# A change to a kernel

A Trainium2 kernel in raw Bass. Each change is traced through the code before it is run; then its result is given, and at the end why.

## The inputs

From the reference program:

~~~python
kernel_name = 'mk_conv_preact_d4_conv_nchw128_r2_4c5b57'
~~~

The reference program's inputs, by name, type and shape:

~~~text
x: float32 [16, 64, 32, 32]
L0_conv_W_in: float32 [128, 64]
L0_conv_conv_w: float32 [64, 1, 4]
L0_conv_conv_b: float32 [64]
L0_conv_W_xproj: float32 [8, 64]
L0_conv_W_dt: float32 [64, 4]
L0_conv_b_dt: float32 [64]
L0_conv_A_log: float32 [64, 2]
L0_conv_D_param: float32 [64]
L0_conv_W_out: float32 [64, 64]
L0_conv_ln_g: float32 [64]
L0_conv_ln_b: float32 [64]
L1_conv_gamma: float32 [64]
L1_conv_beta: float32 [64]
L1_conv_w_lbp: float32 [64, 64, 3, 3]
L1_conv_w_1x1: float32 [64, 64, 1, 1]
L1_conv_b_1x1: float32 [64]
L2_conv_w1: float32 [32, 64]
L2_conv_b1: float32 [32]
L2_conv_a1: float32 []
L2_conv_w2: float32 [32, 64]
L2_conv_b2: float32 [32]
L2_conv_a2: float32 []
L2_conv_wa: float32 [64, 64]
L2_conv_ba: float32 [64]
L2_conv_aa: float32 []
L3_conv_theta_s: float32 [64, 2]
L3_conv_w_dw: float32 [64]
L3_conv_w_pw: float32 [64, 64]
~~~

## The kernel

This version passes the check below. Parts that the changes do not touch are left out, as marked.

~~~python
import numpy as np
import concourse.bass as bass
from concourse import mybir
from concourse.alu_op_type import AluOpType as ALU
from contextlib import ExitStack
F32 = mybir.dt.float32
F32R = mybir.dt.float32r
BF16 = mybir.dt.bfloat16
ACT = mybir.ActivationFunctionType
AX = mybir.AxisListType
P = 128
IMAGES, C, HH, WW = 16, 64, 32, 32
L = HH * WW
HALF = L // 2
PAIRS = IMAGES // 2
# ... lines 16 to 20 left out
PW = WW + 2
# ... lines 22 to 40 left out
NPACK = _at
# ... lines 42 to 44 left out
    def link(self, ins):
        self.k += 1
        ins.then_inc(self.sem, 1)
        self.eng.wait_ge(self.sem, self.base + self.k)
# ... lines 49 to 55 left out
def need(eng, sem, value):
    if not (isinstance(value, int) and value <= 0):
        eng.wait_ge(sem, value)
# ... lines 59 to 62 left out
def build(nc, x, pack, out):
    with ExitStack() as ctx:
        def sb(name, shape, dt=F32):
            return ctx.enter_context(nc.sbuf_tensor(name, shape, dt))
        X = sb("X", [P, PAIRS, L])
        W = sb("W", [P, NPACK])
# ... lines 69 to 75 stand in the diff
        MB = sb("MB", [P, 2, CHUNKS, 2], BF16)
        IB = sb("IB", [P, P], BF16)
        PS = ctx.enter_context(nc.psum_tensor("PS", [P, 8, HALF], F32))
        def mat(name, w=P):
            return W[:, OFF[name]:OFF[name] + w]
        def col(name, n=P):
            return W[0:n, OFF[name]:OFF[name] + 1]
        def bank(n):
            return PS[:, n, :]
        def two(n):
            return PS[:, n:n + 2, :].rearrange("p a b -> p (a b)")
# ... lines 87 to 94 left out
        at = [0]
# ... lines 96 to 113 left out
        SB = small(PAIRS)
        TB = small(PAIRS)
# ... lines 116 to 127 left out
        ONE = small(1)
        XS = RA
        ZS = RB[:, 0:PAIRS * L].rearrange("p (a n) -> p a n", a=PAIRS)
        TMP = RB[:, PAIRS * L:2 * PAIRS * L]
        G = [TMP[:, b * L:(b + 1) * L] for b in range(2)]
        AC = [TMP[:, (2 + b) * L:(3 + b) * L] for b in range(2)]
        def temp(n):
            k = [2 * n, 2 * n + 1]
            return [TMP[:, i * HALF:(i + 1) * HALF] if i < 16 else EX[:, (i - 16) * HALF:(i - 15) * HALF]
# ... lines 137 to 141 left out
        tB = list(zip(temp(5), temp(6)))
        tAB, tBB = [[TMP[:, k * L:(k + 2) * L].rearrange("p (j h m) -> p j h m", j=STATE, h=2)[:, :, h, :]
                     for h in range(2)] for k in (3, 5)]
# ... lines 145 to 155 stand in the diff
            return u[:, 1:HH + 1, 1:WW + 1]
        def stack(b, par, e):
            k = 2 * par + e
            k += 4 * ((b + 2) % 3)
            return R[:, k * L:(k + 1) * L]
        G3 = RA
        SLOTS = 4
        PT = [[RB[:, (2 * n + par) * L:(2 * n + par + 1) * L] for par in range(2)] for n in range(SLOTS)]
        SA = [[t[:, par * L:(par + 1) * L] for par in range(2)]
              for t in (RB[:, 8 * L:10 * L], RB[:, 10 * L:12 * L], EX)]
        V = [v.rearrange("p (c m) -> p c m", c=CHUNKS)
             for v in (RA[:, 4, :], RB[:, 12 * L:13 * L], RB[:, 13 * L:14 * L])]
        GB = [RB[:, 14 * L:15 * L], RA[:, 5, :], RA[:, 6, :]]
# ... lines 169 to 179 stand in the diff
        CG = 16
        D = RB[:, 0:PAIRS * L].rearrange("p (c g) -> p c g", c=C)
        AM = [[RB[:, PAIRS * L + (2 * n + a) * CG * P:PAIRS * L + (2 * n + a + 1) * CG * P]
               .rearrange("p (c m) -> p c m", c=CG) for a in range(2)] for n in range(2)]
        D1 = [EX[:, i * HALF:(i + 1) * HALF] for i in range(2)]
        HAT = [EX[:, i * HALF:(i + 1) * HALF].rearrange("p (c y) -> p c y", c=CG) for i in range(4)]
        HATV = W[:, OFF["e12"]:OFF["e12"] + HALF].rearrange("p (c y) -> p c y", c=CG)
        HATP = W[:, OFF["bc0"]:OFF["bc0"] + HALF].rearrange("p (c y) -> p c y", c=CG)
# ... lines 188 to 199 stand in the diff
            g3_dve g3_act hat_done hat_pool am_zero am_dve am_act tr_mm tr_act tr_dve s1_mm s1_copied s2_mm s2_copied
            bk_mm bk_act bk_dve pw_mm res_done stored""".split()
        s = {n: ctx.enter_context(nc.semaphore(n)) for n in names}
# ... lines 203 to 206 left out
        def transposed_out(copy, n):
            q, xb = divmod(n, 8)
            src = bank(2 + n % 4).rearrange("p (x a c) -> p x a c", x=4, a=2)
            dst = D.rearrange("p c (q a x) -> p q x a c", q=2, a=2)[:, q, 4 * xb:4 * xb + 4]
            for a in range(2):
                last = copy(dst[:, :, a], src[:, :, a])
            return last
        def back_out(copy, n):
            q, xb = divmod(n, 8)
            src = bank(n % 4).rearrange("p (x b y) -> p x b y", x=4, b=4)
            dst = S3[:, 4 * q:4 * q + 4, :].rearrange("p b (y x) -> p x b y", x=WW)[:, 4 * xb:4 * xb + 4]
            return copy(dst, src)
        @block.sync
        def _(sp):
            for p in range(PAIRS):
                sp.dma_start(X[:, p, :], xd[:, p, :]).then_inc(x_in[p], 16)
# ... lines 223 to 233 stand in the diff
                zh, zl = parts_of(q)
                for src, places in ((zh, ((0, 32), (0, 64))), (zl, ((64,), (32,)))):
                    if src is zl:
                        sp.wait_ge(s["lo_done"], 2 * q + 2)
                    for par in range(2):
                        for e in range(2):
                            for r in places[e]:
                                k = 2 * e + par
# ... lines 242 to 249 stand in the diff
            sp.wait_ge(s["stack_in"], 16 * NMOVES * (PAIRS + 1))
            for p in range(PAIRS - 1):
                sp.wait_ge(s["res_done"], 2 * p + 2)
                sp.dma_start(od[:, p, :], X[:, p, :]).then_inc(s["stored"], 16)
            for h in range(2):
                sp.wait_ge(s["res_done"], 2 * PAIRS - 1 + h)
                sp.dma_start(half(od, PAIRS - 1, h), half(X, PAIRS - 1, h)).then_inc(s["stored"], 16)
            sp.wait_ge(s["stored"], 16 * (PAIRS + 1))
        @block.vector
        def _(v):
            ch = Chain(v, s["dve_step"])
            link = ch.link
            def coefs_stat(lo=0, hi=PAIRS):
                for p in range(lo, hi):
                    i = v.bn_aggr(MV[:, p, :], BST[:, p, :, :].rearrange("p h k -> p (h k)"))
                link(i)
                mean, var = MV[:, lo:hi, 0], MV[:, lo:hi, 1]
                link(v.tensor_tensor(SQ[:, lo:hi], mean, mean, ALU.mult))
                v.tensor_tensor(var, var, SQ[:, lo:hi], ALU.add).then_inc(s["stat_ready"], 1)
            def coefs_var(nth, lo=0, hi=PAIRS):
                v.wait_ge(s["group_mm"], nth + 1)
                link(v.tensor_copy(GS[:, lo:hi].rearrange("p a b -> p (a b)"), PS[:, 7, 0:2 * (hi - lo)]))
                link(v.tensor_tensor(SQ[:, lo:hi], GS[:, lo:hi, 0], GS[:, lo:hi, 0], ALU.mult))
                link(v.tensor_tensor(VAR[:, lo:hi], GS[:, lo:hi, 1], SQ[:, lo:hi], ALU.subtract))
                v.tensor_scalar(VAR[:, lo:hi], VAR[:, lo:hi], EPS, None, ALU.add).then_inc(s["var_ready"], 1)
            def coefs_shift(nth, lo=0, hi=PAIRS):
                v.wait_ge(s["pow_done"], nth + 1)
                v.scalar_tensor_tensor(SH[:, lo:hi], GS[:, lo:hi, 0], -1.0, SC[:, lo:hi], ALU.mult, ALU.mult)\
                    .then_inc(s["coef_ready"], 1)
                v.wait_ge(s["coef_ready"], nth + 1)
            def coefs(nth, lo=0, hi=PAIRS):
                coefs_stat(lo, hi)
                coefs_var(nth, lo, hi)
                coefs_shift(nth, lo, hi)
# ... lines 284 to 332 left out
            v.wait_ge(s["exp_a"], 1)
            link(v.tensor_scalar(ANEG, AEXP, -1.0, None, ALU.mult))
            taps(5, 1)
            v.wait_ge(s["wdt_mm"], 1)
            v.tensor_copy(WDT[:, :], PS[:, 6, 0:P]).then_inc(s["setup_done"], 1)
            taps(6, 0)
            taps(7, 1)
            v.wait_ge(s["packed"], 16)
            link(v.tensor_copy(IB[:, :], mat("ident")))
            for par in range(2):
# ... lines 343 to 347 left out
                if par:
                    i.then_inc(s["wout_done"], 1)
# ... lines 350 to 359 left out
            def inputs(p, h):
# ... lines 361 to 364 left out
                v.tensor_tensor(PS[:, 1:3, :], PS[:, 1:3, :], both, ALU.mult).then_inc(s["b_read"], 1)
            def scan(p, h):
# ... lines 367 to 369 left out
                for j in range(STATE):
                    first = 0.0 if h == 0 else tB[0][j][:, HALF - 1:HALF]
                    i = v.tensor_tensor_scan(tB[h][j], tA[h][j], bank(1 + j), first, ALU.mult, ALU.add)
                i.then_inc(s["scan_done"], 1)
            def outputs(p, h):
# ... lines 375 to 377 left out
                v.tensor_tensor(tAB[h], PS[:, 3:5, :], tBB[h], ALU.mult).then_inc(s["c_read"], 1)
# ... lines 379 to 414 left out
            v.wait_ge(s["sums_done"], 2 * PAIRS)
            link(v.tensor_tensor(MV, XSUM[:, :, 0, :], XSUM[:, :, 1, :], ALU.add))
            v.tensor_scalar(MV, MV, 1.0 / L, None, ALU.mult).then_inc(s["stat_ready"], 1)
# ... lines 418 to 428 left out
            v.tensor_reduce(BS, BM, AX.X, ALU.add).then_inc(s["stat_ready"], 1)
            v.wait_ge(s["group_mm"], BN1 + 1)
            link(v.tensor_copy(BT[:, 0:2], PS[:, 7, 0:2]))
            link(v.tensor_tensor(BT[:, 2:3], BT[:, 0:1], BT[:, 0:1], ALU.mult))
            link(v.tensor_tensor(BT[:, 3:4], BT[:, 1:2], BT[:, 2:3], ALU.subtract))
            v.tensor_scalar(BT[:, 3:4], BT[:, 3:4], EPS, None, ALU.add).then_inc(s["var_ready"], 1)
            v.wait_ge(s["pow_done"], BN1 + 1)
            link(v.tensor_tensor(BT[:, 5:6], BT[:, 4:5], col("gamma"), ALU.mult))
            link(v.tensor_tensor(BT[:, 6:7], BT[:, 5:6], BT[:, 0:1], ALU.mult))
            link(v.tensor_tensor(BT[:, 6:7], col("beta"), BT[:, 6:7], ALU.subtract))
# ... lines 439 to 451 stand in the diff
                v.wait_ge(s["conv_mm"], 2 * p + h + 1)
                v.scalar_tensor_tensor(YF[b][:, q], bank(h), 0.0, GF[b][:, q], ALU.max, ALU.add)\
                    .then_inc(s["y1_done"], 1)
            def add1(p, b):
                for h in range(2):
                    v.wait_ge(s["w1_mm"], 2 * p + h + 1)
                    v.scalar_tensor_tensor(half(X, p, h), bank(4 + h), col("b11"), half(X, p, h),
                                           ALU.add, ALU.add).then_inc(s["x1_done"], 1)
                v.wait_ge(s["x1_done"], 2 * p + 2)
# ... lines 461 to 473 stand in the diff
                need(v, s["lo_done"], 2 * q + h - 1)
                v.scalar_tensor_tensor(EF[h], bank(6 + h), OMA, EQ[h], ALU.mult, ALU.add).then_inc(s["zf_done"], 1)
            def biased(q, c):
                v.wait_ge(s["asm_mm"], 2 * q + c + 1)
                ba = mat("ba").unsqueeze(1).to_broadcast([P, CHUNKS // 2, P])
# ... lines 479 to 491 left out
            def maximum(q, n, h):
                par, tile = divmod(n, CHUNKS)
                v.wait_ge(s["s_mm"], 32 * q + 2 * n + h + 1)
                v.tensor_reduce(MX[:, par, tile, h:h + 1], bank(2 + h), AX.X, ALU.max)\
                    .then_inc(s["s_read"], 1)
            def both_parts(q, par):
                v.wait_ge(s["s_read"], 32 * q + 16 * par + 16)
                need(v, s["mrow_mm"], 4 * q - 2 + 2 * par)
                v.tensor_reduce(MXX[:, par, :, 0], MX[:, par], AX.X, ALU.max)
                link(v.tensor_reduce(MB[:, par, :, 0], MX[:, par], AX.X, ALU.max))
                link(v.tensor_reduce(MXX[:, par, :, 1], MB[:, par, :, 0:1], AX.X, ALU.max, negate=True))
                with nc.allow_low_precision(reason="the second part of a maximum in two bf16 parts"):
                    v.tensor_reduce(MB[:, par, :, 1], MXX[:, par], AX.X, ALU.add).then_inc(s["m_ready"], 1)
# ... lines 505 to 508 left out
            def residual(p, h):
                v.tensor_tensor(half(X, p, h), bank(6 + h), half(X, p, h), ALU.add).then_inc(s["x2_done"], 1)
# ... lines 511 to 516 left out
            def attend(p, b, lead=True, lag=True, v0=9, extra={}):
                for n in range(2 * CHUNKS):
                    if n in extra:
                        extra[n]()
                    if lead:
# ... lines 522 to 534 left out
                        if n == 13:
                            both_parts(p + 1, 0)
                    if n in (4, 5):
                        add_first(p, b, n - 4)
                    if lag:
                        if n in (7, 8):
                            scaled(p - 1, n - 7)
                            residual(p - 1, n - 7)
                        if n in (9, 14):
# ... lines 544 to 581 stand in the diff
                                                 15: lambda: coefs_shift(GN2B, 3, PAIRS)})
            with v.Fori(0, 2) as k:
                ch.enter(k, 3 * 6)
                for c in range(3):
                    attend(3 * k + c + 1, (c + 1) % 3)
                ch.leave(2)
            grid = mat("grid", WW).unsqueeze(1).to_broadcast([P, CG, WW])
            def hat(g, a):
                w = HAT[2 * min(g, 1) + a]
                tv = mat(("thy", "thx")[a], C)[:, g * CG:(g + 1) * CG].unsqueeze(2).to_broadcast([P, CG, WW])
# ... lines 592 to 652 left out
            for n in range(16):
# ... lines 654 to 660 left out
                if n in (5, 6, 9, 10):
                    at = 2 * (n % 4 - 1)
# ... lines 663 to 666 left out
            with v.Fori(0, PAIRS // 2) as k:
                for j in range(4):
                    v.wait_ge(s["pw_mm"], 4 * k + j + 1)
                    v.tensor_tensor(half(X, 2 * k + j // 2, j % 2), bank(4 + j),
                                    half(X, 2 * k + j // 2, j % 2), ALU.add).then_inc(s["res_done"], 1)
        @block.scalar
        def _(a):
# ... lines 674 to 676 left out
            a.wait_ge(s["packed_early"], 16)
            act(AEXP, W[:, OFF["al0"]:OFF["al0"] + STATE], ACT.Exp).then_inc(s["exp_a"], 1)
            a.preload_act_table_set("silu_and_others")
            def first(p, b):
                a.wait_ge(s["xz_mm"], 2 * p + 1)
                need(a, s["silux_done"], p - 1)
                act(AC[b], two(2 * b), ACT.Identity, bias=col("cb"), scale=col("cw3")).then_inc(s["tap_done"], 1)
# ... lines 684 to 688 left out
            def soft_parts(p, h):
# ... lines 690 to 692 left out
                act(tE[h], bank(7), ACT.Abs, bias=col("bdt")).then_inc(s["dta_read"], 1)
                need(a, s["da_done"], n - 1)
                need(a, s["dtx_done"], n - 1)
                act(tM[h], bank(7), ACT.Relu, bias=col("bdt")).then_inc(s["dt_read"], 1)
            def soft(p, h):
                n = 2 * p + h
                a.wait_ge(s["dta_read"], n + 1)
                act(tE[h], tE[h], ACT.Exp, scale=-1.0).then_inc(s["e_done"], 1)
# ... lines 701 to 703 left out
                act(bank(0), tE[h], ACT.Identity, bias=ONE).then_inc(s["u_done"], 1)
# ... lines 705 to 716 left out
            a.wait_ge(s["setup_done"], 1)
# ... lines 718 to 734 left out
            def inverse_sd(p, h):
# ... lines 736 to 739 left out
                act(tR[h], tR[h], ACT.Exp, scale=-0.5).then_inc(s["r_done"], 1)
            def sums0(p, h):
# ... lines 742 to 748 left out
                i.then_inc(s["sums_done"], 1)
# ... lines 750 to 773 left out
            with a.Fori(2, PAIRS - 1) as p:
# ... lines 775 to 778 left out
            turn(PAIRS - 1, 0, lead=False)
            turn(PAIRS - 1, 1, lead=False)
            square(PAIRS - 1, 1)
# ... lines 782 to 800 stand in the diff
                act(EQ[h], bank(6 + h), ACT.Identity, bias=AB, scale=col("a12"))
                act(bank(6 + h), bank(6 + h), ACT.Relu, bias=col("b12")).then_inc(s["z_read"], 1)
            def high_z(q, h):
                if h == 0:
                    need(a, s["stack_in"], 16 * NMOVES * q)
                a.wait_ge(s["zf_done"], 2 * q + h + 1)
                act(parts_of(q)[0][:, h * HALF:(h + 1) * HALF], EF[h], ACT.Copy).then_inc(s["hi_done"], 1)
            def probs(p, n):
                j, par = STEPS[n]
                slot = PT[j % SLOTS][par]
# ... lines 811 to 818 left out
                for h in range(2):
                    a.wait_ge(s["t_mm"], 32 * p + 2 * n + h + 1)
                    act(slot[:, h * HALF:(h + 1) * HALF], bank(4 + h), ACT.Exp).then_inc(s["p_ready"], 1)
            def max_rows(q, b, par):
                for h in range(2):
                    a.wait_ge(s["mrow_mm"], 4 * q + 2 * par + h + 1)
                    act(stack(b, par, 0)[96:98, h * HALF:(h + 1) * HALF], PS[96:98, 6 + h, :],
                        ACT.Copy).then_inc(s["m_copied"], 1)
            def product_out(p, h):
# ... lines 828 to 830 left out
                act(OT[h], bank(h), ACT.Copy).then_inc(s["acc_read"], 1)
            def inverse(p, h):
# ... lines 833 to 836 left out
                act(bank(6 + h), bank(6 + h), ACT.Exp, scale=-1.0).then_inc(s["rec_done"], 1)
            def attend(p, b, lead=True, lag=True):
                for n in range(2 * CHUNKS):
                    if n == 15 and lead:
                        max_rows(p + 1, (b + 1) % 3, 0)
                    probs(p, n)
                    if n == 1:
                        max_rows(p, b, 1)
                    if n in (2, 3) and lead:
                        parts(p + 2, n - 2)
                    if n in (2, 3) and lag:
                        product_out(p - 1, n - 2)
                    if n in (4, 5) and lead:
                        high_z(p + 2, n - 4)
# ... lines 851 to 857 stand in the diff
                    high_z(q, h)
            max_rows(0, 0, 0)
            attend(0, 0, lag=False)
            with a.Fori(0, 2) as k:
                for c in range(3):
                    attend(3 * k + c + 1, (c + 1) % 3)
            attend(PAIRS - 1, 1, lead=False)
            def normed3(p):
                act(G3[:, p, :], X[:, p, :], ACT.Identity, scale=SC[:, p:p + 1], bias=SH[:, p:p + 1])\
                    .then_inc(s["g3_act"], 1)
            a.wait_ge(s["coef_ready"], GN3A + 1)
# ... lines 869 to 876 left out
            def place(g, q):
# ... lines 878 to 881 left out
                act(AM[g % 2][0][r, :, 32 * q:32 * q + 32], HAT[2 * min(g, 1)][r], ACT.Relu,
                    bias=ONE[r] if g >= 2 else 0.0).then_inc(s["am_act"], 1)
            a.wait_ge(s["add_done"], 6 * (PAIRS - 1))
            a.wait_ge(s["add_dve"], 6)
            for n in list(range(8)) + list(range(8, 16, 2)):
                if n == 8:
# ... lines 888 to 891 left out
                    a.wait_ge(s["coef_ready"], GN3B + 1)
# ... lines 893 to 907 left out
        def _(g):
            ch = Chain(g, s["pool_step"])
            link = ch.link
            def power(nth, lo=0, hi=PAIRS):
                g.wait_ge(s["var_ready"], nth + 1)
                if nth == BN1:
                    g.tensor_tensor(BT[:, 4:5], BT[:, 3:4], MHALF[:, 0:1], ALU.pow).then_inc(s["pow_done"], 1)
# ... lines 915 to 921 stand in the diff
                    .then_inc(s["g_ready"], 1)
            def add_bias(p):
                g.wait_ge(s["g_ready"], p + 1)
                g.tensor_scalar(X[:, p, :], X[:, p, :], 1.0, col("lnb"), ALU.mult, ALU.add).then_inc(s["xb_done"], 1)
            power(IN_A, 0, 1)
            g.wait_ge(s["coef_ready"], IN_A + 1)
            normal(0)
            power(IN_B, 1, 3)
            g.wait_ge(s["coef_ready"], IN_B + 1)
# ... lines 931 to 935 left out
            g.wait_ge(s["coef_ready"], IN_C + 1)
# ... lines 937 to 943 left out
            g.wait_ge(s["coef_ready"], IN_D + 1)
            normal(6)
            add_bias(5)
# ... lines 947 to 956 stand in the diff
                g.wait_ge(s["dt_read"], n + 1)
                link(g.tensor_tensor(tM[h], tM[h], tU[h], ALU.add))
                g.tensor_tensor(tM[h], tM[h], tE[h], ALU.subtract).then_inc(s["dt_done"], 1)
# ... lines 960 to 976 left out
            with g.Fori(2, PAIRS) as p:
                ch.enter(p - 2, 4)
                soft(p, 0)
                output(p - 1, 1)
                soft(p, 1)
# ... lines 982 to 1000 stand in the diff
                m = min(q, PAIRS - 1)
                g.tensor_scalar(GB[q % 3], X[:, m, :], SC[:, m:m + 1], SH[:, m:m + 1], ALU.mult, ALU.add)\
                    .then_inc(s["gb_ready"], 1)
            def low_z(q):
                for h in range(2):
# ... lines 1006 to 1008 left out
                    cols = slice(h * HALF, (h + 1) * HALF)
                    zh, zl = parts_of(q)
                    g.tensor_tensor(zl[:, cols], EF[h], zh[:, cols], ALU.subtract).then_inc(s["lo_done"], 1)
            def sums(p):
                for j in range(2, CHUNKS):
# ... lines 1014 to 1023 left out
                    if j == 6 and p == 0:
                        g.wait_ge(s["coef_ready"], GN2B + 1)
                        normed(3)
            def clear(k):
                g.memset(RB[:, k * L:(k + 1) * L], 0.0).then_inc(s["am_zero"], 1)
            def minus(b):
                for par in range(2):
                    g.memset(stack(b, par, 1)[96:98, :].bitcast(F32), -1.0).then_inc(s["minus_done"], 1)
# ... lines 1032 to 1045 stand in the diff
                if 0 < p < PAIRS - 2:
                    normed(p + 3)
                if p == PAIRS - 1:
                    power(GN3A, 0, PAIRS - 2)
# ... lines 1050 to 1070 left out
            for gr in (2, 3):
# ... lines 1072 to 1076 left out
                g.tensor_tensor(HAT[2], HAT[2], HATP, ALU.subtract).then_inc(s["hat_pool"], 1)
                g.wait_ge(s["hat_pool"], gr - 1)
        @block.tensor
        def _(t):
            mm = t.matmul
            def group(nth, lo=0, hi=PAIRS):
                t.wait_ge(s["stat_ready"], nth + 1)
                if nth == BN1:
                    i = mm(PS[:, 7, 0:2], mat("batch"), BS)
                else:
                    i = mm(PS[:, 7, 0:2 * (hi - lo)], mat("pairs"), MV[:, lo:hi].rearrange("p a b -> p (a b)"))
                i.then_inc(s["group_mm"], 1)
# ... lines 1089 to 1101 left out
            t.wait_ge(s["packed_early"], 16)
            group(IN_A, 0, 1)
            t.wait_ge(s["coef_ready"], IN_A + 1)
# ... lines 1105 to 1116 left out
            t.wait_ge(s["packed"], 16)
            mm(PS[:, 6, 0:P], W[0:2 * RANK, OFF["dtl"]:OFF["dtl"] + P],
               W[0:2 * RANK, OFF["dtr"]:OFF["dtr"] + P]).then_inc(s["wdt_mm"], 1)
# ... lines 1120 to 1122 left out
            t.wait_ge(s["setup_done"], 1)
            t.wait_ge(s["silux_done"], 1)
            def dt(p, h):
                n = 2 * p + h
                need(t, s["dt_read"], n)
                mm(bank(7), WDT[:, :], half(XS, p, h)).then_inc(s["dt_mm"], 1)
# ... lines 1129 to 1134 left out
            def project_out(p, h):
# ... lines 1136 to 1138 left out
                mm(bank(5), mat("wout"), tY[h]).then_inc(s["o_mm"], 1)
            def variance(p, h):
# ... lines 1141 to 1143 left out
                mm(bank(6), mat("mean64"), tQ[h]).then_inc(s["v_mm"], 1)
# ... lines 1145 to 1160 left out
            turn(0, 0, lag=False)
            t.wait_ge(s["wout_done"], 1)
            turn(0, 1)
            with t.Fori(1, PAIRS - 1) as p:
                turn(p, 0)
                turn(p, 1)
            turn(PAIRS - 1, 0, lead=False)
            turn(PAIRS - 1, 1, lead=False)
            project_out(PAIRS - 1, 1)
            variance(PAIRS - 1, 1)
# ... lines 1171 to 1200 stand in the diff
                    if isinstance(q, int) and q < 2:
                        need(t, s["v_done"], 2 * q)
                    else:
                        t.wait_ge(s["m_copied"], 4 * q - 4)
                mm(bank(6 + h), mat("e12"), GB[b][:, h * HALF:(h + 1) * HALF]).then_inc(s["z_mm"], 1)
            def values(q, b, h):
                if isinstance(q, int) and q < 2:
                    t.wait_ge(s["zf_done"], 4 * q + 1 + h)
                else:
                    t.wait_ge(s["x2_done"], 2 * q - 3 + h)
                for c in range(CHUNKS // 2):
                    at = h * HALF + c * P
                    i = mm(PS[:, 6 + h, c * P:(c + 1) * P], GB[b][:, at:at + P], mat("wa"))
                i.then_inc(s["asm_mm"], 1)
            def rows(q, b, n, h):
                par, tile = divmod(n, CHUNKS)
                if n == 0 and h == 0:
                    t.wait_ge(s["stack_in"], 16 * NMOVES * q + 16 * NMOVES)
                need(t, s["s_read"], 32 * q + 2 * n + h - 1)
                mm(bank(2 + h), stack(b, par, 0)[0:96, tile * P:(tile + 1) * P],
                   stack(b, par, 1)[0:96, h * HALF:(h + 1) * HALF]).then_inc(s["s_mm"], 1)
            def max_rows(q, par):
                if par == 0:
                    t.wait_ge(s["v_done"], 2 * q + 2)
                t.wait_ge(s["m_ready"], 2 * q + par + 1)
                for h in range(2):
                    if par:
                        t.wait_ge(s["m_copied"], 4 * q + h + 1)
                    for c in range(4):
                        i = mm(PS[96:98, 6 + h, c * P:(c + 1) * P], MB[:, par, 4 * h + c, :], IB[:, :])
                    i.then_inc(s["mrow_mm"], 1)
            def scores(p, b, n):
# ... lines 1233 to 1235 left out
                for h in range(2):
                    need(t, s["p_ready"], 32 * p + 2 * n + h - 1)
                    mm(bank(4 + h), stack(b, par, 1)[0:98, j * P:(j + 1) * P],
                       stack(b, par, 0)[0:98, h * HALF:(h + 1) * HALF]).then_inc(s["t_mm"], 1)
# ... lines 1240 to 1250 left out
            def sums(p, b, h):
# ... lines 1252 to 1259 left out
                else:
                    t.wait_ge(s["zf_done"], 2 * p + 7 + h)
# ... lines 1262 to 1267 left out
            def attend(p, b, lead=True, lag=True, first=False):
                for n in range(2 * CHUNKS):
# ... lines 1270 to 1279 left out
                    if n == 2 and not lead:
                        t.wait_ge(s["m_copied"], 4 * PAIRS)
                        group(GN3A, 0, PAIRS - 2)
                    if n in (2, 3) and lead:
                        operands(p + 2, (b + 2) % 3, n - 2)
                    if n in (5, 6) and lag:
                        sums(p - 1, (b + 2) % 3, n - 5)
                    v0 = 7 if first else 9
                    if n in (v0, v0 + 1) and lead:
                        values(p + 1, (b + 1) % 3, n - v0)
                    if n == 12 and first:
                        t.wait_ge(s["v_done"], 4)
# ... lines 1292 to 1320 stand in the diff
            t.wait_ge(s["minus_done"], 5)
            with t.Fori(0, 2) as k:
                for c in range(3):
                    attend(3 * k + c + 1, (c + 1) % 3)
            attend(PAIRS - 1, 1, lead=False)
# ... lines 1326 to 1331 left out
            for n in range(16):
# ... lines 1333 to 1345 left out
                for c in range(4):
                    xx = 4 * xb + c
                    src = G3[:, 4 * q:4 * q + 4, :].rearrange("p b (y x) -> p x (b y)", x=WW)[:, xx]
# ... lines 1349 to 1378 left out
            for n in range(16):
# ... lines 1380 to 1382 left out
                for c in range(4):
                    xx = 4 * xb + c
                    src = E[:, xx, 2 * q:2 * q + 2, :].rearrange("p a c -> p (a c)")
# ... lines 1386 to 1389 left out
            for j in range(4):
                mm(bank(4 + j), mat("wpw"), half(S3, j // 2, j % 2)).then_inc(s["pw_mm"], 1)
            with t.Fori(1, PAIRS // 2) as k:
                for j in range(4):
                    t.wait_ge(s["res_done"], 4 * k + j - 3)
                    mm(bank(4 + j), mat("wpw"), half(S3, 2 * k + j // 2, j % 2)).then_inc(s["pw_mm"], 1)
def _packed(w):
    pack = np.zeros((P, NPACK + 9 * P), np.float32)
# ... lines 1398 to 1401 left out
    def column(name, v, n=2):
        pack[:n * len(v), OFF[name]] = np.tile(v, n)
# ... lines 1404 to 1412 left out
    pack[:, OFF["ba"]:OFF["ba"] + P] = np.tile(w["L2_conv_ba"], 2)[None]
# ... lines 1414 to 1426 left out
    for name, key in (("cb", "L0_conv_conv_b"), ("bdt", "L0_conv_b_dt"), ("dpar", "L0_conv_D_param"),
                      ("lng", "L0_conv_ln_g"), ("lnb", "L0_conv_ln_b"), ("gamma", "L1_conv_gamma"),
                      ("beta", "L1_conv_beta"), ("b11", "L1_conv_b_1x1"), ("wdw", "L3_conv_w_dw")):
# ... lines 1430 to 1432 left out
    pack[:, OFF["b12"]] = np.concatenate([np.tile(w["L2_conv_b%d" % e], 2) for e in (1, 2)])
# ... lines 1434 to 1443 left out
def kernel(**inputs):
# ... lines 1445 to 1449 left out
    args = [nc.dram_tensor(n, a.shape, F32, kind="ExternalInput").ap() for n, a in arrays.items()]
    args.append(nc.dram_tensor("out", arrays["x"].shape, F32, kind="ExternalOutput").ap())
    build(nc, *args)
    return run_bass_kernel_spmd(nc, [arrays], core_ids=[0]).results[0]["out"]
~~~

## The check

Each version is built for the chip and then run in the instruction-level simulator with its race detector on. The run must end, and the outputs must be finite and agree with the reference within bounds. A version can fail by a data race, a semaphore race, a deadlock, NaN or inf, wrong values, a read of memory that it has not written, or a refusal by the build. The simulator fills memory that was never written with NaN and refuses most reads of bytes that still belong to an earlier tile. The race detector takes semaphore waits and drains, with what follows from them, as order. Queue order serves between TensorE's matmuls and transposes, except in the row-tile case below; on another engine it does not order a compute instruction's write after an earlier compute instruction's read, whatever the distance. It also counts as data races, when nothing orders them, two engines on one PSUM bank and 32-partition quadrant, reads included; two matmuls from different row tiles of one tiling mode into one bank and quadrant; and two Pool instructions in which different Q7 cores both read or both write the same 16 partitions, the cores being counted from each operand's start partition. A wait on an engine's compute instruction covers its earlier compute instructions. Most reads of SBUF or PSUM bytes last written under another tensor's name are refused, padding included.

## Change 1, to the kernel above

~~~diff
--- before.py
+++ after.py
@@ -69,7 +69,8 @@
         RA = sb("RA", [P, PAIRS, L])
         RB = sb("RB", [P, 2 * PAIRS * L])
         R = sb("R", [P, 12 * L], F32R)
-        WS = sb("WS", [P, 2, 9, P], F32R)
+        WS = sb("WS", [P, 2, L], F32R)
+        WC = sb("WC", [P, 9, C])
         WDT = sb("WDT", [P, P])
         SM = sb("SM", [P, 512])
         EX = sb("EX", [P, 2 * L])
@@ -145,11 +146,9 @@
         tQ = temp(7)
         tR = temp(8)
         tY = temp(9)
-        LBP = TMP[:, 4 * L:4 * L + 9 * P]
-        def padded(n):
-            return R[:, n * PW * PW:(n + 1) * PW * PW].rearrange("p (a c) -> p a c", a=PW)
-        UH, UL = [padded(0), padded(1)], [padded(2), padded(3)]
-        UF = [TMP[:, b * L:(b + 1) * L] for b in range(2)]
+        PLANES = RB[:, 0:4 * PW * PW].rearrange("p (n a c) -> p n a c", n=4, a=PW)
+        UA, UB = [PLANES[:, b] for b in range(2)], [PLANES[:, 2 + b] for b in range(2)]
+        OF_A, OF_B = slice(0, C), slice(C, P)
         GF = [TMP[:, (2 + b) * L:(3 + b) * L] for b in range(2)]
         YF = [TMP[:, (4 + b) * L:(5 + b) * L] for b in range(2)]
         def inner(u):
@@ -169,11 +168,15 @@
         OT = [RA[:, 7, 0:HALF], RA[:, 7, HALF:L]]
         EQ, EF = [[RA[:, i, h * HALF:(h + 1) * HALF] for h in range(2)] for i in (0, 2)]
         ZEARLY = [R[:, i * L:(i + 1) * L] for i in (5, 6)]
-        ZLATE = [WS[:, i, :, :].rearrange("p a b -> p (a b)")[:, 0:L] for i in range(2)]
+        ZLATE = [WS[:, i, :] for i in range(2)]
         def parts_of(q):
             return ZEARLY if isinstance(q, int) and q < 2 else ZLATE
-        PER = 27
-        FILLS = {(6, 0): (4, 19), (6, 1): (9, 0), (7, 0): (9, 0), (7, 1): (10, 0)}
+        SLOTS1 = 9
+        FILLS = {5: (3, 7), 6: (0, 12), 7: (0, 13)}
+        def fills_at(p, slot):
+            first, count = FILLS[p]
+            start = sum(c for q, (_, c) in FILLS.items() if q < p)
+            return [start + j for j in range(count) if first + j * (SLOTS1 - first) // count == slot]
         STEPS = [(0, 0), (1, 0), (0, 1), (1, 1)] + [(j, par) for j in range(2, CHUNKS) for par in range(2)]
         LAST = [2, 3] + list(range(5, 2 * CHUNKS, 2))
         NMOVES = 12
@@ -188,12 +191,12 @@
         E = RA.rearrange("p b n -> p (b n)").rearrange("p (x g c) -> p x g c", g=4, c=C)
         S3 = RB[:, 0:PAIRS * L].rearrange("p (b n) -> p b n", b=PAIRS)
         IN_A, IN_B, IN_C, IN_D, GN1, BN1, GN2A, GN2B, GN3A, GN3B = range(10)
-        names = """packed_early packed lbp_in zero_done exp_a wdt_mm wout_done setup_done dve_step act_step pool_step
+        names = """packed_early packed wc_in edges_done exp_a wdt_mm wout_done setup_done dve_step act_step pool_step
             stat_ready group_mm var_ready pow_done coef_ready
             g_ready xb_done xz_mm tap_done taps_done silux_done siluz_done
             dt_mm b_mm c_mm o_mm v_mm e_done dta_read u_done dt_read nd_done ln_done dt_done dtx_done
             b_read da_done scan_done c_read hc_done y_done sq_done r_done normed0 blk0_done sums_done
-            u_ready g1_ready uh_done ul_done conv_mm y1_done w1_mm x1_done
+            g1_ready ua_done ub_done shifted conv_mm y1_done w1_mm x1_done
             minus_done gb_ready z_mm z_read zf_done hi_done lo_done stack_in asm_mm asm_done v_part v_done
             s_mm s_read m_ready
             mrow_mm m_copied t_mm p_ready pv_done first_added add_done add_dve sum_mm ln_sum rec_done acc_read x2_done
@@ -223,11 +226,24 @@
                 if p == 0:
                     sp.dma_start(W[:, NLATE:NPACK], pack[:, NLATE:NPACK]).then_inc(s["packed_early"], 16)
             sp.dma_start(W[:, 0:NLATE], pack[:, 0:NLATE]).then_inc(s["packed"], 16)
-            sp.dma_start(LBP, pack[:, NPACK:NPACK + 9 * P]).then_inc(s["lbp_in"], 16)
+            taps9 = pack[:, NPACK:NPACK + 9 * P].rearrange("p (t m) -> p t m", t=9)
+            low_a, low_b = taps9[OF_A, :, 0:C], taps9[OF_B, :, C:P]
+            sp.dma_start(WC[OF_A, 0:3], low_a[:, 0:3]).then_inc(s["wc_in"], 16)
+            sp.dma_start(WC[OF_B, 0:3], low_b[:, 3:6]).then_inc(s["wc_in"], 16)
+            sp.dma_start(WC[OF_A, 3:6], low_a[:, 3:6]).then_inc(s["wc_in"], 16)
+            sp.dma_start(WC[OF_B, 3:6], low_b[:, 0:3]).then_inc(s["wc_in"], 16)
+            sp.dma_start(WC[OF_A, 6:9], low_a[:, 6:9]).then_inc(s["wc_in"], 16)
+            sp.dma_start(WC[OF_B, 6:9], low_b[:, 6:9]).then_inc(s["wc_in"], 16)
+            def shifts(p):
+                b = p % 2
+                rows = slice(PW, PW * PW)
+                to = slice(0, (PW - 1) * PW)
+                for u, done, src, dst in ((UA, "ua_done", OF_A, OF_B), (UB, "ub_done", OF_B, OF_A)):
+                    flat = u[b].rearrange("p a c -> p (a c)")
+                    sp.wait_ge(s[done], p + 1)
+                    sp.dma_start(flat[dst, to], flat[src, rows]).then_inc(s["shifted"], 16)
             def stacked(q, b):
                 need(sp, s["t_mm"], 32 * q - 64)
-                if isinstance(q, int) and q == 1:
-                    sp.wait_ge(s["conv_mm"], 2 * PAIRS)
                 if isinstance(q, int) and q == 2:
                     sp.wait_ge(s["stack_in"], 32 * NMOVES)
                 sp.wait_ge(s["hi_done"], 2 * q + 2)
@@ -242,8 +258,14 @@
                                 sp.dma_start(stack(b, par, e)[r:r + CR, :].bitcast(F32),
                                              src[k * CR:(k + 1) * CR, :].bitcast(F32))\
                                     .then_inc(s["stack_in"], 16)
-            for q in range(3):
-                stacked(q, q)
+            sp.wait_ge(s["edges_done"], 3)
+            for p in range(6):
+                shifts(p)
+            stacked(0, 0)
+            shifts(6)
+            shifts(7)
+            stacked(1, 1)
+            stacked(2, 2)
             with sp.Fori(1, 3) as k:
                 for c in range(3):
                     stacked(3 * k + c, c)
@@ -439,13 +461,6 @@
             link(v.tensor_scalar(SB, SC, BT[:, 5:6], None, ALU.mult))
             v.tensor_scalar(TB, SH, BT[:, 5:6], BT[:, 6:7], ALU.mult, ALU.add).then_inc(s["coef_ready"], 1)
             v.wait_ge(s["coef_ready"], BN1 + 1)
-            def low(p, b):
-                if isinstance(p, int) and p == 0:
-                    v.wait_ge(s["u_ready"], 1)
-                v.wait_ge(s["uh_done"], p + 1)
-                need(v, s["conv_mm"], 2 * p - 2)
-                v.tensor_tensor(inner(UL[b]), UF[b].rearrange("p (y x) -> p y x", y=HH), inner(UH[b]),
-                                ALU.subtract).then_inc(s["ul_done"], 1)
             def relu(p, b, h):
                 v.wait_ge(s["g1_ready"], p + 1)
                 q = slice(h * HALF, (h + 1) * HALF)
@@ -461,13 +476,6 @@
                 for h in range(2):
                     i = stats(p, h)
                 return i
-            def turn1(p, b, lead=True, lag=True):
-                if lead:
-                    low(p + 1, 1 - b)
-                relu(p, b, 0)
-                relu(p, b, 1)
-                if lag:
-                    return add1(p - 1, 1 - b)
             def operands(q, h):
                 v.wait_ge(s["z_read"], 2 * q + h + 1)
                 need(v, s["hi_done"], 2 * q + h - 1)
@@ -544,38 +552,47 @@
                             end_stats(p - 1, n // 14)
                 if lead:
                     both_parts(p + 1, 1)
-            low(0, 0)
-            turn1(0, 0, lag=False)
-            with v.Fori(0, 2) as k:
-                turn1(2 * k + 1, 1)
-                turn1(2 * k + 2, 0)
-            coefs(GN2A, 0, 3)
-            low(6, 0)
-            relu(5, 1, 0)
+            v.wait_ge(s["edges_done"], 3)
+            v.tensor_scalar(inner(UB[0])[OF_B], X[OF_B, 0, :].rearrange("p (y x) -> p y x", y=HH),
+                            SB[OF_B, 0:1], TB[OF_B, 0:1], ALU.mult, ALU.add).then_inc(s["ub_done"], 1)
+            for p in range(4):
+                if p:
+                    i = add1(p - 1, (p - 1) % 2)
+                if p == 3:
+                    link(i)
+                    coefs_stat(0, 3)
+                relu(p, p % 2, 0)
+                if p == 3:
+                    coefs_var(GN2A, 0, 3)
+                relu(p, p % 2, 1)
+            coefs_shift(GN2A, 0, 3)
+            add1(3, 1)
             for h in range(2):
                 operands(0, h)
-            relu(5, 1, 1)
-            add1(4, 0)
-            low(7, 1)
+            relu(4, 0, 0)
+            relu(4, 0, 1)
             for c in range(2):
                 biased(0, c)
                 negative(0, 0, c)
                 positive(0, 0, c)
-            for h in range(2):
-                operands(1, h)
             at = 0
-            for (p, h), (count, _) in FILLS.items():
-                for n in range(at, at + count):
-                    maximum(0, *divmod(n, 2))
-                    if n == 17:
-                        both_parts(0, 0)
-                at += count
-                if h == 1 and p == 7:
-                    both_parts(0, 1)
-                relu(p, p % 2, h)
-                if h == 1 and p == 6:
-                    add1(5, 1)
-            add1(6, 0)
+            for p in (5, 6, 7):
+                first, count = FILLS[p]
+                add1(p - 1, (p - 1) % 2)
+                for k in range(SLOTS1):
+                    if k == 6:
+                        relu(p, p % 2, 0)
+                    if (p, k) == (6, 5):
+                        operands(1, 0)
+                    if (p, k) == (6, 6):
+                        operands(1, 1)
+                    for n in fills_at(p, k):
+                        maximum(0, *divmod(n, 2))
+                        if n == 17:
+                            both_parts(0, 0)
+                        if n == 31:
+                            both_parts(0, 1)
+                relu(p, p % 2, 1)
             link(add1(7, 1))
             attend(0, 0, lag=False, v0=7, extra={8: lambda: coefs_stat(3, PAIRS),
                                                  13: lambda: coefs_var(GN2B, 3, PAIRS),
@@ -782,19 +799,16 @@
             inverse_sd(PAIRS - 1, 1)
             sums0(PAIRS - 1, 0)
             sums0(PAIRS - 1, 1)
-            def high(p, b):
-                a.wait_ge(s["u_ready"], p + 1)
+            def natural(p, u, of, done):
                 need(a, s["conv_mm"], 2 * p - 2)
-                act(inner(UH[b]), UF[b].rearrange("p (y x) -> p y x", y=HH), ACT.Copy)\
-                    .then_inc(s["uh_done"], 1)
-            a.wait_ge(s["zero_done"], 1)
+                act(inner(u[p % 2])[of], X[of, p, :].rearrange("p (y x) -> p y x", y=HH), ACT.Identity,
+                    scale=SB[of, p:p + 1], bias=TB[of, p:p + 1]).then_inc(s[done], 1)
+            a.wait_ge(s["edges_done"], 3)
             a.wait_ge(s["coef_ready"], BN1 + 1)
-            act(inner(UH[0]), X[:, 0, :].rearrange("p (y x) -> p y x", y=HH), ACT.Identity,
-                scale=SB[:, 0:1], bias=TB[:, 0:1]).then_inc(s["uh_done"], 1)
-            high(1, 1)
-            with a.Fori(1, 3) as k:
-                high(2 * k, 0)
-                high(2 * k + 1, 1)
+            natural(0, UA, OF_A, "ua_done")
+            for p in range(1, 6):
+                natural(p, UA, OF_A, "ua_done")
+                natural(p, UB, OF_B, "ub_done")
             def parts(q, h):
                 a.wait_ge(s["z_mm"], 2 * q + h + 1)
                 need(a, s["zf_done"], 2 * q + h - 1)
@@ -851,7 +865,10 @@
                     if n in (5, 6) and lag:
                         inverse(p - 1, n - 5)
             for q in range(2):
-                high(6 + q, q)
+                if q:
+                    for p in (6, 7):
+                        natural(p, UA, OF_A, "ua_done")
+                        natural(p, UB, OF_B, "ub_done")
                 for h in range(2):
                     parts(q, h)
                 for h in range(2):
@@ -915,7 +932,6 @@
                 else:
                     g.tensor_tensor(SC[:, lo:hi], VAR[:, lo:hi], MHALF[:, lo:hi], ALU.pow)\
                         .then_inc(s["pow_done"], 1)
-            g.memset(R[:, 0:4 * PW * PW].bitcast(F32), 0.0).then_inc(s["zero_done"], 1)
             def normal(p):
                 need(g, s["xz_mm"], 2 * p - 2)
                 g.tensor_scalar(G[p % 2], X[:, p, :], SC[:, p:p + 1], SH[:, p:p + 1], ALU.mult, ALU.add)\
@@ -947,10 +963,6 @@
             normal(7)
             add_bias(6)
             add_bias(7)
-            g.wait_ge(s["lbp_in"], 16)
-            link(g.tensor_copy(WS[:, 0, :, :].rearrange("p a b -> p (a b)"), LBP))
-            link(g.tensor_tensor(WS[:, 1, :, :].rearrange("p a b -> p (a b)"), LBP,
-                                 WS[:, 0, :, :].rearrange("p a b -> p (a b)"), ALU.subtract))
             def soft(p, h):
                 n = 2 * p + h
                 g.wait_ge(s["ln_done"], n + 1)
@@ -982,19 +994,17 @@
                 output(p, 0)
                 ch.leave(PAIRS - 2)
             output(PAIRS - 1, 1)
+            g.wait_ge(s["sums_done"], 10)
+            for edge in (PLANES[:, :, 0, :], PLANES[:, :, PW - 1, :], PLANES[:, :, 1:PW - 1, 0:PW:PW - 1]):
+                g.memset(edge, 0.0).then_inc(s["edges_done"], 1)
             power(GN1)
             power(BN1)
             g.wait_ge(s["coef_ready"], BN1 + 1)
-            def u1(p):
-                need(g, s["ul_done"], p - 1)
-                g.tensor_scalar(UF[p % 2], X[:, p, :], SB[:, p:p + 1], TB[:, p:p + 1], ALU.mult, ALU.add)\
-                    .then_inc(s["u_ready"], 1)
             def g1(p):
                 need(g, s["y1_done"], 2 * p - 2)
                 g.tensor_scalar(GF[p % 2], X[:, p, :], SC[:, p:p + 1], SH[:, p:p + 1], ALU.mult, ALU.add)\
                     .then_inc(s["g1_ready"], 1)
-            for p in range(7):
-                u1(p)
+            for p in range(5):
                 g1(p)
             def normed(q):
                 need(g, s["asm_mm"], 2 * q - 4)
@@ -1032,14 +1042,15 @@
                     need(g, s["minus_done"], 2 * b + par)
             power(GN2A, 0, 3)
             g.wait_ge(s["coef_ready"], GN2A + 1)
-            for q in range(3):
-                normed(q)
-            u1(7)
+            normed(0)
+            g1(5)
+            normed(1)
             low_z(0)
+            normed(2)
+            g1(6)
             g1(7)
             low_z(1)
             g.wait_ge(s["lo_done"], 4)
-            g.wait_ge(s["conv_mm"], 2 * PAIRS)
             minus(1)
             g.wait_ge(s["y1_done"], 2 * PAIRS)
             for p in range(PAIRS):
@@ -1171,30 +1182,47 @@
             group(GN1)
             group(BN1)
             t.wait_ge(s["coef_ready"], BN1 + 1)
-            def conv(p, b, h, extra={}):
-                if h == 0:
-                    t.wait_ge(s["uh_done"], p + 1)
-                need(t, s["y1_done"], 2 * p + h - 1)
-                rows = HH // 2
-                for n in range(PER):
-                    w, u = ((0, UH), (1, UH), (0, UL))[n // 9]
-                    if h == 0 and n == 18:
-                        t.wait_ge(s["ul_done"], p + 1)
-                    y, xx = divmod(n % 9, 3)
-                    for step in extra.get(n, ()):
+            BAND = HH // 2
+            def conv_out(of, h):
+                return PS[of, h, :].rearrange("p (y x) -> p y x", y=BAND)
+            def rows01(p, h, dx):
+                b = p % 2
+                y = slice(h * BAND, (h + 1) * BAND)
+                mm(conv_out(OF_A, h), WC[:, dx, :], UA[b][:, y, dx:dx + WW], start=(h == 0 and dx == 0),
+                   stop=(h == 1 and dx == 2))
+                return mm(conv_out(OF_B, h), WC[:, 3 + dx, :], UB[b][:, y, dx:dx + WW],
+                          start=(h == 0 and dx == 0), stop=(h == 1 and dx == 2))
+            def rows2(p, dx):
+                b = p % 2
+                for of, u in ((OF_A, UA), (OF_B, UB)):
+                    for h in range(2):
+                        k = (OF_A, OF_B)[h]
+                        y = h * BAND + 2 - (k is not of)
+                        i = mm(conv_out(of, h), WC[k, 6 + dx, :], u[b][k, y:y + BAND, dx:dx + WW],
+                               start=(h == 1 and dx == 0), stop=(h == 0 and dx == 2))
+                return i
+            def pointwise(p, b, h):
+                t.wait_ge(s["y1_done"], 2 * p + h + 1)
+                need(t, s["x1_done"], 2 * p + h - 1)
+                mm(bank(4 + h), mat("w11"), YF[b][:, h * HALF:(h + 1) * HALF]).then_inc(s["w1_mm"], 1)
+            def turn1(p, extra={}):
+                t.wait_ge(s["shifted"], 32 * p + 32)
+                for k in range(SLOTS1):
+                    if k == 3 and p:
+                        pointwise(p - 1, (p - 1) % 2, 0)
+                        pointwise(p - 1, (p - 1) % 2, 1)
+                    for step in extra.get(k, ()):
                         step()
-                    i = mm(bank(h).rearrange("p (y x) -> p y x", y=rows), WS[:, w, n % 9, :],
-                           u[b][:, h * rows + y:h * rows + y + rows, xx:xx + WW], start=(n == 0), stop=(n == PER - 1))
-                i.then_inc(s["conv_mm"], 1)
-            def pointwise(p, b, h, ahead=True):
-                t.wait_ge(s["y1_done"], 2 * p + 3 if ahead else 2 * p + h + 1)
-                mm(bank(4 + h), mat("w11"), YF[b][:, h * HALF:(h + 1) * HALF]).then_inc(s["w1_mm"], 1)
-            def turn1(p, b, lag=True, extra=({}, {})):
-                conv(p, b, 0, extra[0])
-                conv(p, b, 1, extra[1])
-                if lag:
-                    pointwise(p - 1, 1 - b, 0)
-                    pointwise(p - 1, 1 - b, 1)
+                    if k < 3:
+                        need(t, s["y1_done"], 2 * p - 1)
+                        rows01(p, 0, k)
+                    elif k < 6:
+                        need(t, s["y1_done"], 2 * p)
+                        i = rows2(p, k - 3)
+                    else:
+                        i = rows01(p, 1, k - 6)
+                    if k in (5, 8):
+                        i.then_inc(s["conv_mm"], 1)
             def operands(q, b, h):
                 if h == 0:
                     t.wait_ge(s["gb_ready"], q + 1)
@@ -1292,29 +1320,21 @@
                         group(GN2B, 3, PAIRS)
                     if n == 14 and lead:
                         max_rows(p + 1, 0)
-            turn1(0, 0, lag=False)
-            with t.Fori(0, 2) as k:
-                turn1(2 * k + 1, 1)
-                turn1(2 * k + 2, 0)
-            turn1(5, 1, extra=({18: [lambda: group(GN2A, 0, 3)]},
-                               {18: [lambda: t.wait_ge(s["coef_ready"], GN2A + 1), lambda: operands(0, 0, 0)],
-                                20: [lambda: operands(0, 0, 1)]}))
-            extras, at = {(6, 0): {2: [lambda: values(0, 0, 0)], 5: [lambda: values(0, 0, 1)],
-                                   16: [lambda: operands(1, 1, 0)], 18: [lambda: operands(1, 1, 1)]}}, 0
-            for key, (count, start) in FILLS.items():
-                for j in range(count):
-                    extras.setdefault(key, {}).setdefault(start + j * (PER - start) // count, [])\
-                        .append(lambda m=at + j: rows(0, 0, *divmod(m, 2)))
-                at += count
-            extras[7, 1].setdefault(22, []).extend([lambda: t.wait_ge(s["zf_done"], 4), lambda: max_rows(0, 0)])
-            turn1(6, 0, extra=(extras[6, 0], extras[6, 1]))
-            conv(7, 1, 0, extras[7, 0])
-            conv(7, 1, 1, extras[7, 1])
-            for p in (6, 7):
-                for h in range(2):
-                    if p == 7:
-                        t.wait_ge(s["x1_done"], 13 + h)
-                    pointwise(p, p % 2, h, p == 6)
+            t.wait_ge(s["wc_in"], 6 * 16)
+            extras = {3: {8: [lambda: group(GN2A, 0, 3)]},
+                      4: {3: [lambda: t.wait_ge(s["coef_ready"], GN2A + 1), lambda: operands(0, 0, 0)],
+                          4: [lambda: operands(0, 0, 1)]},
+                      5: {1: [lambda: values(0, 0, 0)], 2: [lambda: values(0, 0, 1)]},
+                      6: {3: [lambda: operands(1, 1, 0)], 4: [lambda: operands(1, 1, 1)]},
+                      7: {6: [lambda: t.wait_ge(s["zf_done"], 4), lambda: max_rows(0, 0)]}}
+            for p in FILLS:
+                for k in range(SLOTS1):
+                    for m in fills_at(p, k):
+                        extras[p].setdefault(k, []).append(lambda m=m: rows(0, 0, *divmod(m, 2)))
+            for p in range(PAIRS):
+                turn1(p, extras.get(p, {}))
+            for h in range(2):
+                pointwise(7, 1, h)
             t.wait_ge(s["minus_done"], 1)
             t.wait_ge(s["x1_done"], 2 * PAIRS)
             attend(0, 0, lag=False, first=True)
~~~

### Trace

1. The diff, in order.
 - Buffers: `WS` becomes [P,2,L], used only by `ZLATE`; new `WC` [P,9,C] fp32.
 - `LBP`, `UH`, `UL`, `UF` go. `PLANES` = RB[:, 0:4624] appears as `UA`, `UB` (two each, 34x34 fp32).
 - `FILLS`, `SLOTS1`, `fills_at` replace `PER`.
 - Semaphores: `wc_in`, `edges_done`, `ua_done`, `ub_done`, `shifted` in; `lbp_in`, `zero_done`, `u_ready`, `uh_done`, `ul_done` out.
 - SP: six `WC` loads, `shifts(p)` before and among `stacked`.
 - DVE: `low` goes; writes `UB[0]` natural half for p=0; new order of relu, add1, coefs and fills.
 - ACT: `natural` writes the planes.
 - Pool: edge memsets after `sums_done` 10; `u1` goes.
 - PE: `rows01`, `rows2` into banks 0 and 1; new `turn1`.

2. Space. `WS` plus `WC` is 2048+576 = 2624 elements against 2304, so 1280 bytes more per partition. `NPACK` is left out, so the total cannot be formed.

3. Weights. `WC[OF_A,0:3]` holds kernel row 0 and `WC[OF_B,0:3]` row 1; `WC[OF_A,3:6]` row 1 and `WC[OF_B,3:6]` row 0; 6:9 is row 2 in both halves. PE waits `wc_in` for 96 = 6*16, the total of all increments, so no partial count is trusted there.

4. Does the convolution use the right rows? `shifts` copies flat[34:1156] into flat[0:1122] of the other half, so the shifted row y is padded row y+1. For `UA`, partitions 0:64 meet row y with kernel row 0 and 64:128 meet y+1 with kernel row 1. In `rows2`, the natural half starts at `h*BAND + 2`, the shifted half one row less; the largest shifted row is 32, which holds padded row 33. The result is finite and correct in form.

5. PSUM groups. Bank 0 starts in `rows01(p,0,0)` and stops in `rows2` dx=2, h=0. Bank 1 starts in `rows2` dx=0, h=1 and stops in `rows01(p,1,2)`. The A and B outputs lie in different quadrants, and the Trainium skill's PSUM page says a first matmul clears only the quadrants it writes. In `rows2`, row tile 0 writes bank 0 and row tile 64 writes bank 1, so no two row tiles of that mode share a bank. The full-row matmuls are another mode.

6. Reuse of banks. For p=3: `need(t, s["y1_done"], 5)` before bank 0, 6 before bank 1; relu(2,0) gives 5 and relu(2,1) gives 6. That closes. The increment at k==5 sits on the last `rows2` matmul, and a wait on it covers the earlier ones, bank 0's last among them.

7. Planes over old data. `ZS` pairs 0 to 4 overlap RB 0:4624, and Pool waits `sums_done` 10 before the edges. The readers of `ZS` are in left-out lines. The three memsets cover row 0, row 33 and columns 0 and 33 of rows 1 to 32, with no overlap. Later `PT` writes follow `t_mm`, which comes after every convolution on PE.

8. Who increments `ub_done`? First DVE: `v.tensor_scalar(inner(UB[0])[OF_B], ...).then_inc(s["ub_done"], 1)`. Then ACT: `natural(p, UB, OF_B, "ub_done")` for p = 1 to 7. SP's `shifts(0)` runs `sp.wait_ge(s[done], p + 1)`, that is `ub_done` >= 1, and then copies `UB[0]`. Can ACT's increment for p=1 arrive before DVE's for p=0? ACT waits `edges_done` 3 and `coef_ready` BN1+1, then runs natural(0,UA), natural(1,UA), natural(1,UB). In `natural`, `need(a, s["conv_mm"], 2 * p - 2)` is 0 for p=1, so it emits no wait. DVE waits `edges_done` 3 and runs its one instruction. Nothing on ACT depends on that DVE instruction, and nothing on DVE holds ACT back.

9. So the wait for 1 can be met by either of two increments from two engines with no order between them. If ACT's comes first, SP copies `UB[0]` while DVE is still writing it, or before. The next wait, for 2, needs both, so only p=0 is exposed here; for p >= 2 the increments follow from one engine.
 `ua_done` is incremented by ACT alone, in order, so that one closes.

10. `shifted`. PE waits 32p+32. Are shifts(p) and shifts(p+1) kept apart? natural(p+1) needs `conv_mm` 2p, which convolution p-1 delivers. Thus shifts(0) and shifts(1) can be in flight together, and PE's wait for 32 can be filled partly by the second pair's increments. The Trainium skill's DMA page warns of exactly this: two DMAs in flight on one semaphore let a wait pass early, and completion is not FIFO per issuing engine. shifts(2) does wait: natural(2) needs `conv_mm` 2, after convolution 0. A second ambiguous wait, on the same footing for p and p+1 throughout.

11. Overwrites of a plane. natural(p) waits convolution p-2, which itself waited for `shifted` of p-2, so the copies' reads are over, given a sound `shifted`. add1(p) writing X after natural(p) read it is ordered through conv_mm, y1_done and w1_mm.

12. Deadlock? PE turn1(3) slot 8 `group(GN2A)` needs `stat_ready` from `coefs_stat(0,3)`, which follows add1(2), fed by pointwise(2) at slot 3 of turn1(3). relu(3,0) needs the slot 5 increment and precedes `coefs_var`. In turn1(4), pointwise(3) at slot 3 precedes the `coef_ready` wait, while DVE runs coefs_shift before add1(3,1). Pool's g1(4) needs `y1_done` 6, from relu(2,1), then power(GN2A). No cycle. Fills sum to 7+12+13 = 32 on both sides.

13. Weighing. Values, banks and waits elsewhere hold on the printed lines. Two waits can be met by different increments: `ub_done` >= 1, from DVE or ACT, and `shifted` >= 32p+32. The first exists in the code on every schedule, at the first pair, before any convolution. An early copy of `UB[0]` is its consequence only when ACT wins. The forecast is a semaphore race.

Verdict before the run: it fails with a semaphore race (chance of passing: 7 in 100).

### Result

The version failed with a semaphore race.

~~~text
SemaphoreRace: SP (I-72) waits for semaphore $149 ub_done >= 1, which can be met by Activation (I-2420) (incremented it to 1) and also by DVE (I-635) (incremented it to 2): on hardware the wait may pass after either.
~~~

## Trying a fix

Steps 8 and 9 name it: SP's `ub_done` >= 1 is met by Activation's `natural(1, UB, ...)` or DVE's `UB[0]` write. Step 10's `shifted` has the same slip. Contrary to step 12, PE's ninth-plus fills also deadlock against DVE's early `add1(5)`.

~~~diff
--- before.py
+++ after.py
@@ -197,5 +197,5 @@
             dt_mm b_mm c_mm o_mm v_mm e_done dta_read u_done dt_read nd_done ln_done dt_done dtx_done
             b_read da_done scan_done c_read hc_done y_done sq_done r_done normed0 blk0_done sums_done
-            g1_ready ua_done ub_done shifted conv_mm y1_done w1_mm x1_done
+            g1_ready ua_done ub_done shifted0 shifted1 conv_mm y1_done w1_mm x1_done
             minus_done gb_ready z_mm z_read zf_done hi_done lo_done stack_in asm_mm asm_done v_part v_done
             s_mm s_read m_ready
@@ -242,5 +242,5 @@
                     flat = u[b].rearrange("p a c -> p (a c)")
                     sp.wait_ge(s[done], p + 1)
-                    sp.dma_start(flat[dst, to], flat[src, rows]).then_inc(s["shifted"], 16)
+                    sp.dma_start(flat[dst, to], flat[src, rows]).then_inc(s["shifted%d" % b], 16)
             def stacked(q, b):
                 need(sp, s["t_mm"], 32 * q - 64)
@@ -579,6 +579,7 @@
             for p in (5, 6, 7):
                 first, count = FILLS[p]
-                add1(p - 1, (p - 1) % 2)
                 for k in range(SLOTS1):
+                    if k == 3:
+                        add1(p - 1, (p - 1) % 2)
                     if k == 6:
                         relu(p, p % 2, 0)
@@ -807,4 +808,5 @@
             a.wait_ge(s["coef_ready"], BN1 + 1)
             natural(0, UA, OF_A, "ua_done")
+            a.wait_ge(s["ub_done"], 1)
             for p in range(1, 6):
                 natural(p, UA, OF_A, "ua_done")
@@ -1207,5 +1209,5 @@
                 mm(bank(4 + h), mat("w11"), YF[b][:, h * HALF:(h + 1) * HALF]).then_inc(s["w1_mm"], 1)
             def turn1(p, extra={}):
-                t.wait_ge(s["shifted"], 32 * p + 32)
+                t.wait_ge(s["shifted%d" % (p % 2)], 32 * (p // 2) + 32)
                 for k in range(SLOTS1):
                     if k == 3 and p:
~~~

ACT's increments now follow DVE's. With `shifted` split by parity, pair p+2 copies only after convolution p. In `turn1(6)` slot 1, fill 9 needs `s_read` 8; DVE had read 7, then waited in `add1(5)` for slot 3's `pointwise`. Moving `add1` to slot 3 follows PE's order, and every later fill then finds its reads. One semaphore is added. Left-out lines and a further hidden race remain the risk. Chance of passing: 76 in 100.

The patched version passed the check.

The run confirms that the five hunks together pass, though not on a chip; none was tested alone, and no run showed the deadlock. The patch cures the fault. "ninth-plus fills" is off: fill 9 is the tenth, and fills 7 and 8 pass. The `ub_done` wait also holds back `natural(1, UA, ...)`, which did not need it; before `natural(1, UB, ...)` it would keep that overlap with DVE.

## Why change 1 failed

The message names two increments that can each meet one wait. The rule is that an increment that a wait does not count, and that could help to meet it in place of one it counts, must be ordered after that wait, or after the increments that the wait counts; Activation's was ordered after neither. Before the change ACT alone incremented `uh_done`, and no DMA copied planes. On hardware the values could be wrong: SP may copy `UB[0]` before DVE has written it.

The deadlock's rule is that of two engines that feed each other, neither may wait for work that the other has placed behind a wait for the first one's later work; before the change `add1(5, 1)` came after pair 6's fills, and so did its `pointwise` on PE.

The trace in hindsight. Steps 8 and 9 decided it.

Step 12, "No cycle", is false: `rows` 9 needs `s_read` 8, and only 7 come before `add1(5, 1)`, whose `pointwise` is two slots later. Step 13's "waits elsewhere hold" falls with it.

Step 9, "for 2, needs both", is false: once SP passes on ACT's first increment, convolution 0 can run, `conv_mm` reaches 2, and `natural(2, UB, ...)` makes 2 without DVE.

Step 10's `shifted` fault fits the code; the message does not test it, and the patched version lacks it. Step 7 rested partly on left-out readers of `ZS`.

To carry over. When one instance of a repeated producer is moved to another engine, check whether the next instance's increment can meet the first wait. When a consumer is moved ahead of interleaved work, recount which matmul slot feeds it.
